# A change to a kernel

A Trainium2 kernel in raw Bass. Each change is traced through the code before it is run; then its result is given, and at the end why.

## The inputs

From the reference program:

~~~python
kernel_name = 'mk_decoder_postln_d1_seqx_r4_4ea1a5'
~~~

The reference program's inputs, by name, type and shape:

~~~text
x: float32 [4, 512, 512]
ctx_1024: float32 [4, 512, 256]
L0_attn_Wq: float32 [512, 1024]
L0_attn_Wk: float32 [512, 1024]
L0_attn_Wv: float32 [512, 2048]
L0_attn_Wg: float32 [512, 2048]
L0_attn_Ws: float32 [512, 1024]
L0_attn_Wo: float32 [2048, 512]
L0_attn_g_norm_weight: float32 [128]
L0_xattn_Wq: float32 [128, 256]
L0_xattn_bq: float32 [128]
L0_xattn_Wk: float32 [128, 256]
L0_xattn_bk: float32 [128]
L0_ffn_w_gate: float32 [2048, 512]
L0_ffn_w_up: float32 [2048, 512]
L0_ffn_w_down: float32 [512, 2048]
~~~

## The kernel

This version passes the check below. Parts that the changes do not touch are left out, as marked.

~~~python
import numpy as np
from contextlib import ExitStack
import concourse.bass as bass
from concourse import mybir
F = mybir.dt.float32
R = mybir.dt.float32r
BF = mybir.dt.bfloat16
ALU = mybir.AluOpType
ACT = mybir.ActivationFunctionType
AX = mybir.AxisListType
NB, T, D = 4, 512, 512
NHP = 8
TOK = NB * T
EPS = 1e-5
MAGIC = 12582912.0
FF = 2048
class Program:
    ENGINES = ("sync", "tensor", "vector", "scalar", "gpsimd")
    def __init__(self, nc, ctx):
        self.nc, self.ctx = nc, ctx
        self.queue = {e: [] for e in self.ENGINES}
        self.sem, self.count, self.seen = {}, {}, {}
    def wait(self, e, *tokens):
        for t in tokens:
            if t is None:
                continue
            name, value = t
            if self.seen.get((e, name), 0) < value:
                self.seen[(e, name)] = value
                sem = self.sem[name]
                self.queue[e].append(lambda eng, sem=sem, value=value: eng.wait_ge(sem, value))
    def emit(self, e, fn, sig=None, by=1):
        if sig is None:
            self.queue[e].append(lambda eng: fn(eng))
            return None
        if sig not in self.sem:
            self.sem[sig] = self.ctx.enter_context(self.nc.semaphore(sig))
            self.count[sig] = 0
        self.count[sig] += by
        sem = self.sem[sig]
        self.queue[e].append(lambda eng: fn(eng).then_inc(sem, by))
        return (sig, self.count[sig])
    def dma(self, e, out, in_, sig):
        return self.emit(e, lambda eng: eng.dma_start(out, in_), sig, 16)
    def play(self):
        with self.nc.Block() as block:
            for e in self.ENGINES:
                def run(eng, e=e):
                    for fn in self.queue[e]:
                        fn(eng)
                {"sync": block.sync, "tensor": block.tensor, "vector": block.vector,
                 "scalar": block.scalar, "gpsimd": block.gpsimd}[e](run)
class Bank:
    def __init__(self, ap):
        self.ap, self.free = ap, []
def build(nc, x, xT, Wq, Wk, Wv, Wg, Ws, Wo, gw, cT, xWqT, xbq, xWkT, xbk, wgT, wuT, wdT, cst, out,
          NSTEP=32):
    with ExitStack() as top:
        p = Program(nc, top)
        wait, emit, dma = p.wait, p.emit, p.dma
        def sb(name, shape, dt=F, ctx=top):
            return ctx.enter_context(nc.sbuf_tensor(name, shape, dt))
        banks = [Bank(top.enter_context(nc.psum_tensor(f"bank{i}", [128, 512], F))) for i in range(8)]
        turn = [0]
        def take():
            b = banks[turn[0] % 8]
            turn[0] += 1
            wait("tensor", *b.free)
            b.free = []
            return b
        def mm(o, l, r, start, stop, sig=None):
            return emit("tensor", lambda e: e.matmul(o, l, r, start=start, stop=stop), sig)
        def tp(o, i, idn, sig=None):
            return emit("tensor", lambda e: e.transpose(o, i, idn), sig)
        def act(o, i, f, sig=None, **k):
            return emit("scalar", lambda e: e.activation(o, i, f, **k), sig)
        def tt(e, o, a, b, op, sig=None):
            return emit(e, lambda g: g.tensor_tensor(o, a, b, op), sig)
        def ts(e, o, a, s1, s2, op0, op1=None, sig=None):
            if op1 is None:
                return emit(e, lambda g: g.tensor_scalar(o, a, s1, s2, op0), sig)
            return emit(e, lambda g: g.tensor_scalar(o, a, s1, s2, op0, op1), sig)
        def stt(o, a, s, b, op0, op1, sig=None):
            return emit("vector", lambda g: g.scalar_tensor_tensor(o, a, s, b, op0, op1), sig)
        def copy(e, o, i, sig=None):
            if e == "scalar":
                return act(o, i, ACT.Copy, sig)
            return emit(e, lambda g: g.tensor_copy(o, i), sig)
        def memset(e, o, v, sig=None):
            return emit(e, lambda g: g.memset(o, v), sig)
        Y = sb("Y", [128, 16, 512])
        C = sb("C", [128, 5, 128])
        half = sb("half", [128, 17])
        ws = sb("ws", [128, 3, 4])
        pt = sb("pt", [128, 3, 8])
        scratch = nc.dram_tensor("w3_scratch", (3, 128, 8192), BF).ap()
        IDN, ONE = C[:, 0, :], C[:, 2, :]
        c_in = dma("sync", C[:], cst.rearrange("a p n -> p a n"), "const_in")
        A = ExitStack()
# ... lines 100 to 103 left out
        RAW = sb("RAW", [128, 2, 1024], F, A)
        BW = sb("BW", [128, 1024], BF, A)
        Woh = sb("Woh", [128, 2, 512], R, A)
        Wol = sb("Wol", [128, 2, 512], R, A)
        QB = sb("QB", [128, 2, 4, 2, 128], F, A)
        KT = sb("KT", [128, 512], F, A)
        ET = sb("ET", [128, 2, 512], F, A)
        V = sb("V", [128, 2, 4, 256], F, A)
        U = sb("U", [128, 2, 4, 256], F, A)
        Kt = sb("Kt", [128, 3, 128], F, A)
        Et = sb("Et", [128, 4, 128], F, A)
        HK = sb("HK", [128, 3, 128], F, A)
        HV = sb("HV", [128, 3, 256], F, A)
        ZT = sb("ZT", [128, 512], F, A)
        OKN = sb("OKN", [128, 512], F, A)
        WB = sb("WB", [128, 4, 2, 128], F, A)
        AM = sb("AM", [128, 4, 2, 128], F, A)
        OG = sb("OG", [128, 4, 2, 128], F, A)
# ... lines 122 to 126 left out
        MB = C[:, 1:2, :].broadcast_to([128, 4, 128])
        wait("vector", c_in)
        m_half = memset("vector", half[:, 0:16], -0.5, "half_made")
        m_mg = memset("vector", half[:, 16:17], MAGIC, "half_made")
# ... lines 131 to 138 left out
        def split(dst_h, dst_l, raw, ready, free_dst, slot, name, lo="gpsimd"):
            wait("scalar", *ready, *free_dst)
            h = act(dst_h, raw, ACT.Copy, name + "_hi")
            wait(lo, *ready, h, *free_dst)
            l = tt(lo, dst_l, raw, dst_h, ALU.subtract, name + "_lo_" + lo)
            raw_free[slot] = l
            return l
        def load(parts, n, slot):
            wait("sync", raw_free.get(slot))
            ready = [dma("sync", dst(slots[slot][:, 0:n]), src, f"raw{slot}_in") for dst, src in parts]
            return slot, slots[slot][:, 0:n], [ready[-1]]
        tasks, issued, loaded, fetched = [], [], {}, [0]
        def fetch(key, parts, n, slot=None):
            if slot is not None:
                return load(parts, n, slot)
            at = tasks.index(key)
            for k in tasks[len(issued):at + 2]:
                loaded[k] = load(*chunks[k], len(issued) % 2)
                issued.append(k)
            assert issued.index(key) == at == fetched[0]
            fetched[0] += 1
            return loaded[key]
        def load_x(b, where=(None, None), lo="gpsimd"):
            for hc in range(2):
                cs = slice(2 * hc, 2 * hc + 2)
                slot, raw, ready = load([(lambda r: r.rearrange("p (c t) -> p c t", c=2),
                                          x_raw[:, cs, b * T:(b + 1) * T])], 1024, where[hc])
                l = split(XTh[:, cs, b * T:(b + 1) * T], XTl[:, cs, b * T:(b + 1) * T],
                          raw.rearrange("p (c t) -> p c t", c=2), ready, [], slot, "x", lo)
            x_ready.append(l)
        w_ready, w_free = {}, {"Q": [], "K": [], "S": [], "VG": [], "WO": []}
        WOFF = {"Q": 0, "K": 128, "S": 256, "VG": 384}
        wd = {k: w.rearrange("(c p) n -> p c n", p=128) for k, w in
              {"Q": Wq, "K": Wk, "S": Ws, "V": Wv, "G": Wg}.items()}
        def load_w(hp, kind, where=(None, None), lo="gpsimd"):
# ... lines 174 to 186 left out
            else:
                slot, raw, ready = fetch((kind, hp), *chunks[kind, hp], where[0])
                v = raw.rearrange("p (h n) -> p h n", h=2)
                wait("vector", *ready, gw_in)
                g = ts("vector", v, v, gwc[:, 0:1], 0.5, ALU.mult, ALU.mult, "wo_scaled")
                w_ready[kind, hp] = split(Woh[:], Wol[:], v, [g], w_free["WO"], slot, "w", lo)
        wsrc = [w.rearrange("(c p) n -> p c n", p=128) for w in (wgT, wuT, wdT)]
        chunks = {}
        for hp in range(NHP):
# ... lines 196 to 215 left out
        for n in range(1, NSTEP - 1):
# ... lines 217 to 220 left out
            elif n % 4 == 2:
                tasks += [("Q", hp + 1), ("K", hp + 1), ("S", hp + 1)] * (hp + 1 < NHP) + f() \
                    + [("VG", hp + 1, 0), ("VG", hp + 1, 1)] * (hp + 1 < NHP) + f()
# ... lines 224 to 227 left out
        def passes(o, lh, ll, rh, rl, n, sig):
            tok = None
            k = 0
            for c in range(n):
                for a, b in ((lh, rh), (lh, rl), (ll, rh)):
                    k += 1
                    tok = mm(o, a(c), b(c), k == 1, k == 3 * n, sig if k == 3 * n else None)
            return tok
        def project(s):
            hp, b, par = s.hp, s.b, s.par
            ts_ = slice(b * T, (b + 1) * T)
            for kind in ("Q", "K", "S"):
                o = WOFF[kind]
                bk = take()
                wait("tensor", x_ready[b], w_ready[kind, hp])
                t = passes(bk.ap[:], lambda c: Wh[:, c, o:o + 128], lambda c: Wl[:, c, o:o + 128],
                           lambda c: XTh[:, c, ts_], lambda c: XTl[:, c, ts_], 4, "proj_" + kind)
                w_free[kind] = [t]
                if kind == "Q":
                    pv = bk.ap[:].rearrange("p (i t) -> p i t", i=4)
                    wait("scalar", t, z_qb, s.before2 and s.before2.ok_done)
                    q0 = act(QB[0:64, par, :, 0, :], pv[0:64], ACT.Copy, "q_evac", scale=0.125)
                    s.q_done = act(QB[64:128, par, :, 1, :], pv[64:128], ACT.Copy, "q_evac", scale=0.125)
                    bk.free = [s.q_done]
                elif kind == "K":
                    wait("scalar", t, s.before and s.before.a_done, s.before and s.before.tr1_done)
                    s.k_done = copy("scalar", KT[:], bk.ap[:], "k_evac")
                    bk.free = [s.k_done]
                else:
                    wait("vector", t, s.before2 and s.before2.a2_done, s.before2 and s.before2.z_made)
                    cl = ts("vector", ET[:, par, :], bk.ap[:], -32.0, 32.0, ALU.max, ALU.min, "s_clip")
                    bk.free = [cl]
# ... lines 260 to 462 left out
        def ternary():
            for k in range(3):
                for j in range(8):
                    key = ("F", 0, k, j)
                    slot, raw, ready = fetch(key, *chunks[key])
                    wait("scalar", *ready)
                    ab = raw_free[slot] = act(raw, raw, ACT.Abs, "w3_abs", accum_out=pt[:, k, j:j + 1])
                    yield
# ... lines 471 to 473 left out
            b = take()
            wait("tensor", t)
            t = mm(b.ap[:, 0:3], ONE, ws[:, :, 3], True, True, "w3_total")
            wait("vector", t)
# ... lines 478 to 484 left out
            for k in range(3):
                for j in range(8):
                    key = ("F", 1, k, j)
                    slot, raw, ready = fetch(key, *chunks[key])
                    wait("gpsimd", *ready, m)
                    c1 = ts("gpsimd", raw, raw, ws[:, k, 0:1], ws[:, k, 2:3], ALU.min, ALU.max, "w3_clip")
                    wait("scalar", c1, m, m_mg)
                    c2 = act(raw, raw, ACT.Identity, "w3_round", scale=ws[:, k, 1:2], bias=half[:, 16:17])
                    wait("gpsimd", c2, stored[-1] if stored else None)
                    c3 = raw_free[slot] = ts("gpsimd", BW[:], raw, -MAGIC, 1.0, ALU.add, ALU.mult, "w3_made")
                    wait("gpsimd", c3)
                    stored.append(dma("gpsimd", scratch[k][:, 1024 * j:1024 * j + 1024], BW[:], "w3_store"))
                    yield
# ... lines 498 to 507 left out
        y_in = [dma("sync", Y[:, 4 * b:4 * b + 4, :], x[b].rearrange("(i p) d -> p i d", p=128), f"y_in{b}")
                for b in range(NB)]
        wait("vector", *(raw_free[k] for k in ("AM", "OG", "V", "U")))
        wait("scalar", *(raw_free[k] for k in ("AM", "OG", "V", "U")))
        steps = []
# ... lines 513 to 521 left out
        def go(g, k=1):
            for _ in range(k):
                next(g, None)
        tern = ternary()
        go(steps[0].pr, 7)
        for n, s in enumerate(steps[:-1]):
# ... lines 528 to 541 left out
            if n:
                go(steps[n - 1].at)
            go(nx)
# ... lines 545 to 548 left out
            if n:
# ... lines 550 to 552 left out
        s1 = steps[-1]
        W3 = sb("W3", [128, 3, 8192], BF)
        XI = sb("XI", [128, 4, 512])
        X1h = sb("X1h", [128, 4, 512], R)
        X1l = sb("X1l", [128, 4, 512], R)
        CH, CL = X1h[:, 0:2], X1l[:, 0:2]
        XH = sb("XH", [128, 2, 2, 128], R)
        XL = sb("XL", [128, 2, 2, 128], R)
        QK = sb("QK", [128, 2, 2, 512], R)
        ATh = sb("ATh", [128, 4, 512], R)
        ATl = sb("ATl", [128, 4, 512], R)
        XB = sb("XB", [128, 2])
        xs = sb("xs", [128, 4, 4])
        st = sb("st", [128, 4, 6])
        mv = sb("mv", [128, 4, 2])
        rs = sb("rs", [128, 4])
        ax = sb("ax", [128, 2, 5, 4])
        XQ = sb("XQ", [128, 4, 512], BF)
        XT = sb("XT", [128, 2, 4, 512], BF)
        HR = sb("HR", [128, 2, 128], R)
        IDB = sb("IDB", [128, 128], BF)
# ... lines 574 to 576 left out
        fs = sb("fs", [128, 2, 12])
        TG = sb("TG", [128, 2, 512])
        HS = sb("HS", [128, 2, 512])
# ... lines 580 to 582 left out
        H2 = sb("H2", [128, 2048])
        HQ = sb("HQ", [128, 2048], BF)
        HT = sb("HT", [128, 16, 128], BF)
        WG = W3[:, 0, :].rearrange("p (c n) -> p c n", c=4)
        WU = W3[:, 1, :].rearrange("p (c n) -> p c n", c=4)
        WD = W3[:, 2, :].rearrange("p (c n) -> p c n", c=16)
        for e in ("sync", "scalar", "vector"):
            wait(e, w_free["VG"][0], *raw_free.values(), stored[-1])
        XW = XI[:, 2:3, :].rearrange("p a (k c d) -> p (a k) c d", k=2, c=2)
        xw_in = dma("sync", XW[:, 0], xWqT.rearrange("(c p) n -> p c n", p=128), "xw_in")
# ... lines 593 to 595 left out
        prev = {}
        w3_in = []
        def norm(b, name, ready):
            wait("vector", *ready)
            for i in range(4):
                t = emit("vector", lambda e, i=i: e.bn_stats(st[:, i, :], Y[:, 4 * b + i, :]), name + "_stats")
            wait("vector", t)
            for i in range(4):
                t = emit("vector", lambda e, i=i: e.bn_aggr(mv[:, i, :], st[:, i, :]), name + "_aggr")
            wait("vector", t)
            t = ts("vector", rs[:], mv[:, :, 1], EPS, None, ALU.add, None, name + "_var")
            wait("gpsimd", t)
            t = tt("gpsimd", rs[:], rs[:], half[:, 0:4], ALU.pow, name + "_rstd")
            wait("vector", t)
            for i in range(4):
                t = ts("vector", Y[:, 4 * b + i, :], Y[:, 4 * b + i, :], mv[:, i, 0:1], rs[:, i:i + 1],
                       ALU.subtract, ALU.mult, name + "_applied")
            return t
        def cross(b):
            wait("sync", prev.get("xq"))
            cin = dma("sync", XI[:, 0:2], cT.rearrange("(c p) t -> p c t", p=128)[:, :, b * T:(b + 1) * T], "ctx_in")
            if b == 0:
# ... lines 618 to 621 left out
                for k in range(3):
                    w3_in.append(dma("sync", W3[:, k, :], scratch[k], f"w3_in{k}"))
            wait("scalar", cin, prev.get("xm"))
            ch = act(CH, XI[:, 0:2], ACT.Copy, "ctx_hi")
            wait("vector", ch, prev.get("xm"))
            cl = tt("vector", CL, XI[:, 0:2], CH, ALU.subtract, "ctx_lo")
            yield
            wait("tensor", cl, prev["xw"])
            for k in range(2):
                bk = take()
                t = passes(bk.ap[:], lambda c: XH[:, k, c, :], lambda c: XL[:, k, c, :],
                           lambda c: CH[:, c, :], lambda c: CL[:, c, :], 2, "qk_proj")
                wait("scalar", t, xb_in, prev.get("energy"))
                h = act(QK[:, k, 0, :], bk.ap[:], ACT.Identity, "qk_hi", bias=XB[:, k:k + 1])
                wait("vector", h, prev.get("energy"), xb_in)
                l = stt(QK[:, k, 1, :], bk.ap[:], XB[:, k:k + 1], QK[:, k, 0, :], ALU.add, ALU.subtract, "qk_lo")
                bk.free = [l]
            proj = t
            yield
            for i in range(4):
                bk = take()
                n = slice(128 * i, 128 * i + 128)
                wait("tensor", l)
                for k, (a, c) in enumerate(((0, 0), (0, 1), (1, 0))):
                    t = mm(bk.ap[:], QK[:, 0, a, n], QK[:, 1, c, :], k == 0, k == 2, "energy")
                wait("vector", t)
                m = emit("vector", lambda e, bk=bk, i=i: e.tensor_reduce(xs[:, i, 0:1], bk.ap[:], AX.X, ALU.max), "e_max")
                wait("vector", m)
                m = ts("vector", xs[:, i, 1:2], xs[:, i, 0:1], -1.0, None, ALU.mult, None, "e_max")
                wait("scalar", m, cl)
                ex = act(XI[:, i, :], bk.ap[:], ACT.Exp, "e_exp2", bias=xs[:, i, 1:2], accum_out=xs[:, i, 2:3])
                bk.free = [ex]
                wait("vector", ex)
                r = emit("vector", lambda e, i=i: e.reciprocal(xs[:, i, 3:4], xs[:, i, 2:3]), "e_recip")
                wait("vector", r)
                at = ts("vector", XI[:, i, :], XI[:, i, :], xs[:, i, 3:4], None, ALU.mult, None, "att_made")
                if i == 1:
                    yield
            prev["energy"] = t
            n1 = norm(b, "n1", [steps[28 + b].y_add if NSTEP == 32 else s1.y_add, y_in[b], prev.get("n2")])
            yield
            for c in range(4):
                bk = take()
                wait("tensor", at)
                for i in range(4):
                    tu = tp(bk.ap[:, 128 * i:128 * i + 128], XI[:, i, 128 * c:128 * c + 128], IDN, "att_turned")
                wait("scalar", tu, prev.get("xm"))
                h = act(ATh[:, c, :], bk.ap[:], ACT.Copy, "att_hi")
                wait("vector", h)
                al = tt("vector", ATl[:, c, :], bk.ap[:], ATh[:, c, :], ALU.subtract, "att_lo")
                bk.free = [al]
            yield
            for c in range(4):
                bk = take()
                wait("tensor", n1)
# ... lines 677 to 683 left out
            yield
            wait("tensor", x1l, al)
            ready = []
            for i in range(4):
# ... lines 688 to 691 left out
                wait("vector", t)
# ... lines 693 to 695 left out
                ready.append(a)
                if i == 1:
                    yield
            prev["xm"] = t
            yield
            n2 = prev["n2"] = norm(b, "n2", ready)
            q = ax[:, b % 2]
            wait("vector", n2)
            t = emit("vector", lambda e: e.tensor_reduce(q[:, 0, :], Y[:, 4 * b:4 * b + 4, :], AX.X, ALU.max,
                                                         apply_absolute_value=True), "x_absmax")
            wait("vector", t)
# ... lines 707 to 718 left out
            wait("vector", t, prev.get("xq_turned"))
            t = prev["xq"] = ts("vector", XQ[:], XI[:], -MAGIC, 127.0, ALU.add, ALU.min, "xq_made")
            yield
            for k in range(2):
                bk = take()
                wait("tensor", prev["xq"], hr)
                v = bk.ap[:].bitcast(BF).rearrange("p (c t) -> p c t", c=2)
                for c in range(2):
                    for i in range(4):
                        t = tp(v[:, c, 128 * i:128 * i + 128], XQ[:, i, 256 * k + 128 * c:256 * k + 128 * c + 128],
                               IDB[:], "xq_turned")
                wait("scalar", t, gate_done.get(b - 2))
                e = act(XT[:, b % 2, 2 * k:2 * k + 2, :], v, ACT.Copy, "xt_evac")
# ... lines 732 to 735 left out
        gate_done, xt_ready = {}, {}
        s1.y_prev = steps[-5].y_add if NSTEP > 4 else None
        cr = cross(0)
# ... lines 739 to 748 left out
        go(cr)
        go(s1.at)
        go(cr)
# ... lines 752 to 755 left out
        for e in ("scalar", "vector", "gpsimd"):
            wait(e, s1.ott, s1.og_done, s1.wb_done)
        hr = act(HR[:], C[:, 3:5, :], ACT.Copy, "had_made")
        hr = act(IDB[:], IDN, ACT.Copy, "had_made")
        go(s1.at)
        for e in ("scalar", "vector", "gpsimd"):
            wait(e, s1.y_mm)
        go(cr)
        go(cr)
        h_made, turned, turned2, had, had2, h1_done, h2_done, hq_done, ht_done, down = ({} for _ in range(10))
        split1, split2 = {}, {}
        h_turned = {}
        def gate(n):
            i, q = divmod(n, 4)
            b, k = i // 4, n % 2
            xt, xscales = xt_ready[b]
            bg, bu = take(), take()
            wait("tensor", xt, *w3_in)
            for w, bk, nm in ((WG, bg, "gate"), (WU, bu, "up")):
                for c in range(4):
                    t = mm(bk.ap[:], XT[:, b % 2, c, 128 * (i % 4):128 * (i % 4) + 128],
                           w[:, c, 512 * q:512 * q + 512], c == 0, c == 3, nm)
                if nm == "gate":
                    tg = t
            gate_done[b] = t
            wait("scalar", tg, xscales, h_made.get(n - 2))
            th = act(TG[:, k, :], bg.ap[:], ACT.Tanh, "gate_tanh", scale=ax[:, b % 2, 2, i % 4:i % 4 + 1])
            wait("vector", th)
            a = stt(TG[:, k, :], TG[:, k, :], 1.0, bg.ap[:], ALU.add, ALU.mult, "gate_act")
            bg.free = [a]
            wait("vector", a, t, h_turned.get(n - 2))
            h_made[n] = tt("vector", HS[:, k, :], TG[:, k, :], bu.ap[:], ALU.mult, "h_made")
            bu.free = [h_made[n]]
        def turn_blocks(n, src, ready, k, read, name):
            bt = take()
            wait("tensor", ready)
            for c in range(4):
                t = tp(bt.ap[:, 128 * c:128 * c + 128], src[:, 128 * c:128 * c + 128], IDN, name)
            wait("scalar", t, read)
            h = act(SPh[:, k, :], bt.ap[:], ACT.Copy, "sp_hi")
            wait("vector", h, read)
            l = tt("vector", SPl[:, k, :], bt.ap[:], SPh[:, k, :], ALU.subtract, "sp_lo")
            bt.free = [l]
            return t, l
        def spread(k, ready, which, name):
            bh = take()
            wait("tensor", ready, hr)
            for c in range(4):
                o = slice(128 * c, 128 * c + 128)
                mm(bh.ap[:, o], SPh[:, k, o], HR[:, which, :], True, False)
                t = mm(bh.ap[:, o], SPl[:, k, o], HR[:, which, :], False, True, name)
            return bh, t
        def turn1(n):
            h_turned[n], split1[n] = turn_blocks(n, HS[:, n % 2, :], h_made[n], n % 2, had.get(n - 2), "h_turned")
        def had1(n):
            i, q = divmod(n, 4)
            bh, had[n] = spread(n % 2, split1[n], 0, "had")
            wait("scalar", had[n], turned2.get(4 * i - 5))
            e = act(H1[:, i % 2, :].rearrange("p (j k r) -> p k j r", j=16, k=16)[:, 4 * q:4 * q + 4],
                    bh.ap[:].rearrange("p (k j r) -> p k j r", k=4, j=16), ACT.Copy, "h1_evac")
            bh.free = [e]
            h1_done[i] = e
        def turn2(n):
            i, q = divmod(n, 4)
            turned2[n], split2[n] = turn_blocks(n, H1[:, i % 2, 512 * q:512 * q + 512], h1_done[i], 2 + n % 2,
                                         had2.get(n - 2), "h1_turned")
        def had_2(n):
            i, q = divmod(n, 4)
            bh, had2[n] = spread(2 + n % 2, split2[n], 1, "had2")
            wait("scalar", had2[n], hq_done.get(i - 1))
            e = act(H2[:, 512 * q:512 * q + 512], bh.ap[:], ACT.Copy, "h2_evac")
            bh.free = [e]
            wait("vector", e)
            h2_done[n] = emit("vector", lambda g: g.tensor_reduce(
                fs[:, i % 2, q:q + 1], H2[:, 512 * q:512 * q + 512], AX.X, ALU.max, apply_absolute_value=True), "h_absmax")
        def quantise(i):
            f = fs[:, i % 2]
            b = i // 4
            wait("vector", h2_done[4 * i + 3])
            t = emit("vector", lambda g: g.tensor_reduce(f[:, 4:5], f[:, 0:4], AX.X, ALU.max), "h_scale")
            c0 = 1.0 / np.sqrt(np.float32(FF))
            t = ts("vector", f[:, 5:6], ax[:, b % 2, 4, i % 4:i % 4 + 1], float(c0), None, ALU.mult, None, "h_scale")
            wait("vector", t)
            t = tt("vector", f[:, 6:7], f[:, 4:5], f[:, 5:6], ALU.mult, "h_scale")
            wait("vector", t)
            t = ts("vector", f[:, 6:7], f[:, 6:7], EPS, 1.0 / 128, ALU.max, ALU.mult, "h_scale")
            wait("vector", t)
            t = emit("vector", lambda g: g.reciprocal(f[:, 7:8], f[:, 6:7]), "h_scale")
            wait("vector", t)
            t = tt("vector", f[:, 8:9], f[:, 7:8], f[:, 5:6], ALU.mult, "h_scale")
            ts("vector", f[:, 9:10], f[:, 6:7], ws[:, 2, 0:1], None, ALU.mult, None, "h_scale")
            wait("scalar", t)
            t = act(H2[:], H2[:], ACT.Identity, "h_round", scale=f[:, 8:9], bias=half[:, 16:17])
            wait("vector", t, ht_done.get(i - 1))
            hq_done[i] = ts("vector", HQ[:], H2[:], -MAGIC, 127.0, ALU.add, ALU.min, "hq_made")
        def turn_q(i):
            for k in range(2):
                bk = take()
                wait("tensor", hq_done[i])
                v = bk.ap[:].bitcast(BF).rearrange("p (c t) -> p c t", c=8)
                for c in range(8):
                    t = tp(v[:, c, :], HQ[:, 1024 * k + 128 * c:1024 * k + 128 * c + 128], IDB[:], "hq_turned")
                e_ = "scalar" if k == 0 else "vector"
                wait(e_, t, down.get(i - 1))
                h_turned["q", i, k] = copy(e_, HT[:, 8 * k:8 * k + 8, :], v, f"hq_evac{k}")
                bk.free = [h_turned["q", i, k]]
            ht_done[i] = t
        def down_y(i):
            f = fs[:, i % 2]
            bk = take()
            wait("tensor", h_turned["q", i, 0], h_turned["q", i, 1])
            for j in range(16):
                t = mm(bk.ap[:], HT[:, j, :], WD[:, j, :], j == 0, j == 15, "down")
            down[i] = t
            wait("vector", t)
            y = Y[:, i, :]
            a = stt(y, bk.ap[:], f[:, 9:10], y, ALU.mult, ALU.add, "ffn_add")
            bk.free = [a]
            k = i % 2
            wait("vector", a)
            t = emit("vector", lambda g: g.bn_stats(st3[:, k, :], y), "n3_stats")
            wait("vector", t)
            t = emit("vector", lambda g: g.bn_aggr(mv3[:, k, :], st3[:, k, :]), "n3_aggr")
            wait("vector", t)
            t = ts("vector", rs3[:, k:k + 1], mv3[:, k, 1:2], EPS, None, ALU.add, None, "n3_var")
            wait("gpsimd", t)
            n3[i] = tt("gpsimd", rs3[:, k:k + 1], rs3[:, k:k + 1], half[:, 0:1], ALU.pow, "n3_rstd")
        def store(i):
            k = i % 2
            y = Y[:, i, :]
            wait("vector", n3[i])
            t = ts("vector", y, y, mv3[:, k, 0:1], rs3[:, k:k + 1], ALU.subtract, ALU.mult, "n3_applied")
            wait("sync", t)
            outs.append(dma("sync", out[i // 4, 128 * (i % 4):128 * (i % 4) + 128, :], y, "out"))
        n3, outs = {}, []
        WHEN = {1: 1, 2: 1, 3: 1, 4: 1, 5: 1, 6: 1, 7: 1, 8: 1, 9: 1, 13: 1}
        for n in range(64 + 15):
# ... lines 893 to 896 left out
            if 0 <= n - 1 < 64:
                turn1(n - 1)
            if 0 <= n - 6 < 64:
                turn2(n - 6)
            if 0 <= n - 2 < 64:
                had1(n - 2)
            if 0 <= n - 7 < 64:
                had_2(n - 7)
                if (n - 7) % 4 == 3:
                    quantise((n - 7) // 4)
            if n < 48:
                go(cr, WHEN.get(n % 16, 0))
            if n % 4 == 0 and 0 <= (n - 12) // 4 < 16:
                turn_q((n - 12) // 4)
            if n % 4 == 1 and 0 <= (n - 13) // 4 < 16:
                down_y((n - 13) // 4)
            if n % 4 == 2 and 0 <= (n - 14) // 4 < 16:
                store((n - 14) // 4)
        wait("sync", outs[-1])
        p.play()
def constants():
    i = np.arange(128)
    bits = lambda n: np.array([[1 - 2 * (bin(a & b).count("1") & 1) for b in range(n)] for a in range(n)])
    return np.stack([np.eye(128), i[None, :] >= i[:, None], np.ones((128, 128)), bits(128),
                     np.kron(bits(16), np.eye(8))]).astype(np.float32)
def kernel(**inputs):
# ... lines 923 to 931 left out
        cT=turn(a["ctx_1024"].reshape(TOK, 256)),
# ... lines 933 to 936 left out
    aps = {k: nc.dram_tensor(k, v.shape, mybir.dt.from_np(v.dtype), kind="ExternalInput").ap()
           for k, v in arrays.items()}
    aps["out"] = nc.dram_tensor("out", (NB, T, D), F, kind="ExternalOutput").ap()
# ... lines 940 to 943 left out
~~~

## The check

Each version is built for the chip and then run in the instruction-level simulator with its race detector on. The run must end, and the outputs must be finite and agree with the reference within bounds. A version can fail by a data race, a semaphore race, a deadlock, NaN or inf, wrong values, a read of memory that it has not written, or a refusal by the build. The simulator fills memory that was never written with NaN and refuses most reads of bytes that still belong to an earlier tile.

## Change 1, to the kernel above

~~~diff
--- before.py
+++ after.py
@@ -220,7 +220,7 @@
                 tasks += f() + [("WO", hp)] + f()
             elif n % 4 == 2:
                 tasks += [("Q", hp + 1), ("K", hp + 1), ("S", hp + 1)] * (hp + 1 < NHP) + f() \
-                    + [("VG", hp + 1, 0), ("VG", hp + 1, 1)] * (hp + 1 < NHP) + f()
+                    + [("VG", hp + 1, 0), ("VG", hp + 1, 1)] * (hp + 1 < NHP)
             else:
                 tasks += f() + f()
         class Step:
@@ -486,10 +486,10 @@
                 for j in range(8):
                     key = ("F", 1, k, j)
                     slot, raw, ready = fetch(key, *chunks[key])
-                    wait("gpsimd", *ready, m)
-                    c1 = ts("gpsimd", raw, raw, ws[:, k, 0:1], ws[:, k, 2:3], ALU.min, ALU.max, "w3_clip")
-                    wait("scalar", c1, m, m_mg)
-                    c2 = act(raw, raw, ACT.Identity, "w3_round", scale=ws[:, k, 1:2], bias=half[:, 16:17])
+                    wait("scalar", *ready, m, m_mg)
+                    c1 = act(raw, raw, ACT.Identity, "w3_round", scale=ws[:, k, 1:2], bias=half[:, 16:17])
+                    wait("gpsimd", c1)
+                    c2 = ts("gpsimd", raw, raw, MAGIC - 1.0, MAGIC + 1.0, ALU.max, ALU.min, "w3_clip")
                     wait("gpsimd", c2, stored[-1] if stored else None)
                     c3 = raw_free[slot] = ts("gpsimd", BW[:], raw, -MAGIC, 1.0, ALU.add, ALU.mult, "w3_made")
                     wait("gpsimd", c3)
@@ -539,14 +539,14 @@
             if n:
                 go(tern)
             go(s.at)
+            go(nx)
             if n:
                 go(steps[n - 1].at)
-            go(nx)
             go(s.at)
             go(nx)
             go(s.at)
             go(nx)
-            if n:
+            if n and n % 4 != 2:
                 go(tern)
         go(tern, 99)
         A.close()
@@ -567,20 +567,21 @@
         mv = sb("mv", [128, 4, 2])
         rs = sb("rs", [128, 4])
         ax = sb("ax", [128, 2, 5, 4])
-        XQ = sb("XQ", [128, 4, 512], BF)
-        XT = sb("XT", [128, 2, 4, 512], BF)
+        XQ01 = C[:, 1:5, :].rearrange("p a n -> p (a n)").bitcast(BF).rearrange("p (i d) -> p i d", i=2)
+        XQ23 = XI[:, 0, :].bitcast(BF).rearrange("p (i d) -> p i d", i=2)
+        XT = sb("XT", [128, 4, 512], BF)
+        UB = sb("UB", [128, 512])
         HR = sb("HR", [128, 2, 128], R)
         IDB = sb("IDB", [128, 128], BF)
         st3 = sb("st3", [128, 2, 6])
         mv3 = sb("mv3", [128, 2, 2])
         rs3 = sb("rs3", [128, 2])
         fs = sb("fs", [128, 2, 12])
-        TG = sb("TG", [128, 2, 512])
-        HS = sb("HS", [128, 2, 512])
+        HS = sb("HS", [128, 4, 512])
         SPh = sb("SPh", [128, 4, 512], R)
         SPl = sb("SPl", [128, 4, 512], R)
         H1 = sb("H1", [128, 2, 2048])
-        H2 = sb("H2", [128, 2048])
+        H2 = sb("H2", [128, 2, 2048])
         HQ = sb("HQ", [128, 2048], BF)
         HT = sb("HT", [128, 16, 128], BF)
         WG = W3[:, 0, :].rearrange("p (c n) -> p c n", c=4)
@@ -588,32 +589,29 @@
         WD = W3[:, 2, :].rearrange("p (c n) -> p c n", c=16)
         for e in ("sync", "scalar", "vector"):
             wait(e, w_free["VG"][0], *raw_free.values(), stored[-1])
-        XW = XI[:, 2:3, :].rearrange("p a (k c d) -> p (a k) c d", k=2, c=2)
+        XW = XI[:, 0:1, :].rearrange("p a (k c d) -> p (a k) c d", k=2, c=2)
         xw_in = dma("sync", XW[:, 0], xWqT.rearrange("(c p) n -> p c n", p=128), "xw_in")
         xw_in = dma("sync", XW[:, 1], xWkT.rearrange("(c p) n -> p c n", p=128), "xw_in")
         xb_in = dma("sync", XB[:, 0:1], xbq.rearrange("(p a) -> p a", a=1), "xb_in")
         xb_in = dma("sync", XB[:, 1:2], xbk.rearrange("(p a) -> p a", a=1), "xb_in")
         prev = {}
         w3_in = []
-        def norm(b, name, ready):
+        def centre(b, i, name, ready):
             wait("vector", *ready)
-            for i in range(4):
-                t = emit("vector", lambda e, i=i: e.bn_stats(st[:, i, :], Y[:, 4 * b + i, :]), name + "_stats")
-            wait("vector", t)
-            for i in range(4):
-                t = emit("vector", lambda e, i=i: e.bn_aggr(mv[:, i, :], st[:, i, :]), name + "_aggr")
-            wait("vector", t)
-            t = ts("vector", rs[:], mv[:, :, 1], EPS, None, ALU.add, None, name + "_var")
+            t = emit("vector", lambda e: e.bn_stats(st[:, i, :], Y[:, 4 * b + i, :]), name + "_stats")
+            wait("vector", t)
+            t = emit("vector", lambda e: e.bn_aggr(mv[:, i, :], st[:, i, :]), name + "_aggr")
+            wait("vector", t)
+            t = ts("vector", rs[:, i:i + 1], mv[:, i, 1:2], EPS, None, ALU.add, None, name + "_var")
             wait("gpsimd", t)
-            t = tt("gpsimd", rs[:], rs[:], half[:, 0:4], ALU.pow, name + "_rstd")
-            wait("vector", t)
-            for i in range(4):
-                t = ts("vector", Y[:, 4 * b + i, :], Y[:, 4 * b + i, :], mv[:, i, 0:1], rs[:, i:i + 1],
-                       ALU.subtract, ALU.mult, name + "_applied")
-            return t
+            return tt("gpsimd", rs[:, i:i + 1], rs[:, i:i + 1], half[:, 0:1], ALU.pow, name + "_rstd")
+        def normalise(b, i, name, ready):
+            y = Y[:, 4 * b + i, :]
+            wait("vector", ready)
+            return ts("vector", y, y, mv[:, i, 0:1], rs[:, i:i + 1], ALU.subtract, ALU.mult, name + "_applied")
         def cross(b):
             wait("sync", prev.get("xq"))
-            cin = dma("sync", XI[:, 0:2], cT.rearrange("(c p) t -> p c t", p=128)[:, :, b * T:(b + 1) * T], "ctx_in")
+            cin = dma("sync", XI[:, 2:4], cT.rearrange("(c p) t -> p c t", p=128)[:, :, b * T:(b + 1) * T], "ctx_in")
             if b == 0:
                 wait("scalar", xw_in)
                 h = act(XH[:], XW, ACT.Copy, "xw_hi")
@@ -622,11 +620,15 @@
                 for k in range(3):
                     w3_in.append(dma("sync", W3[:, k, :], scratch[k], f"w3_in{k}"))
             wait("scalar", cin, prev.get("xm"))
-            ch = act(CH, XI[:, 0:2], ACT.Copy, "ctx_hi")
-            wait("vector", ch, prev.get("xm"))
-            cl = tt("vector", CL, XI[:, 0:2], CH, ALU.subtract, "ctx_lo")
+            ch = act(CH, XI[:, 2:4], ACT.Copy, "ctx_hi")
+            lo = "vector" if b == 0 else "gpsimd"
+            wait(lo, ch, prev.get("xm"))
+            cl = tt(lo, CL, XI[:, 2:4], CH, ALU.subtract, "ctx_lo" if b == 0 else "ctx_lo_g")
+            y_done = [steps[28 + b].y_add if NSTEP == 32 else s1.y_add, y_in[b], prev.get("n2")]
+            rst = [centre(b, i, "n1", y_done) for i in (0, 1)]
             yield
             wait("tensor", cl, prev["xw"])
+            ls = []
             for k in range(2):
                 bk = take()
                 t = passes(bk.ap[:], lambda c: XH[:, k, c, :], lambda c: XL[:, k, c, :],
@@ -637,7 +639,17 @@
                 l = stt(QK[:, k, 1, :], bk.ap[:], XB[:, k:k + 1], QK[:, k, 0, :], ALU.add, ALU.subtract, "qk_lo")
                 bk.free = [l]
             proj = t
-            yield
+            rst += [centre(b, i, "n1", y_done) for i in (2, 3)]
+            yield
+            exps = []
+            def scale_rows():
+                for i, ex in exps:
+                    wait("vector", ex)
+                    r = emit("vector", lambda e, i=i: e.reciprocal(xs[:, i, 3:4], xs[:, i, 2:3]), "e_recip")
+                    wait("vector", r)
+                    prev["att"] = ts("vector", XI[:, i, :], XI[:, i, :], xs[:, i, 3:4], None, ALU.mult, None,
+                                     "att_made")
+                exps.clear()
             for i in range(4):
                 bk = take()
                 n = slice(128 * i, 128 * i + 128)
@@ -645,24 +657,26 @@
                 for k, (a, c) in enumerate(((0, 0), (0, 1), (1, 0))):
                     t = mm(bk.ap[:], QK[:, 0, a, n], QK[:, 1, c, :], k == 0, k == 2, "energy")
                 wait("vector", t)
-                m = emit("vector", lambda e, bk=bk, i=i: e.tensor_reduce(xs[:, i, 0:1], bk.ap[:], AX.X, ALU.max), "e_max")
-                wait("vector", m)
-                m = ts("vector", xs[:, i, 1:2], xs[:, i, 0:1], -1.0, None, ALU.mult, None, "e_max")
-                wait("scalar", m, cl)
+                m = emit("vector", lambda e, bk=bk, i=i: e.tensor_reduce(xs[:, i, 1:2], bk.ap[:], AX.X, ALU.max,
+                                                                         negate=True), "e_max")
+                wait("scalar", m, cl, prev["xw"], prev.get("xq_turned"))
                 ex = act(XI[:, i, :], bk.ap[:], ACT.Exp, "e_exp2", bias=xs[:, i, 1:2], accum_out=xs[:, i, 2:3])
                 bk.free = [ex]
-                wait("vector", ex)
-                r = emit("vector", lambda e, i=i: e.reciprocal(xs[:, i, 3:4], xs[:, i, 2:3]), "e_recip")
-                wait("vector", r)
-                at = ts("vector", XI[:, i, :], XI[:, i, :], xs[:, i, 3:4], None, ALU.mult, None, "att_made")
+                if i == 2:
+                    scale_rows()
+                exps.append((i, ex))
                 if i == 1:
+                    n1 = [normalise(b, i, "n1", rst[i]) for i in (0, 1)]
                     yield
             prev["energy"] = t
-            n1 = norm(b, "n1", [steps[28 + b].y_add if NSTEP == 32 else s1.y_add, y_in[b], prev.get("n2")])
-            yield
+            n1 += [normalise(b, i, "n1", rst[i]) for i in (2, 3)]
+            yield
+            scale_rows()
+            if b:
+                yield
             for c in range(4):
                 bk = take()
-                wait("tensor", at)
+                wait("tensor", prev["att"])
                 for i in range(4):
                     tu = tp(bk.ap[:, 128 * i:128 * i + 128], XI[:, i, 128 * c:128 * c + 128], IDN, "att_turned")
                 wait("scalar", tu, prev.get("xm"))
@@ -670,10 +684,11 @@
                 wait("vector", h)
                 al = tt("vector", ATl[:, c, :], bk.ap[:], ATh[:, c, :], ALU.subtract, "att_lo")
                 bk.free = [al]
-            yield
+                if c % 2:
+                    yield
             for c in range(4):
                 bk = take()
-                wait("tensor", n1)
+                wait("tensor", *n1)
                 for i in range(4):
                     t = tp(bk.ap[:, 128 * i:128 * i + 128], Y[:, 4 * b + i, 128 * c:128 * c + 128], IDN, "x1_turned")
                 wait("scalar", t, proj)
@@ -681,29 +696,31 @@
                 wait("vector", h, proj)
                 x1l = tt("vector", X1l[:, c, :], bk.ap[:], X1h[:, c, :], ALU.subtract, "x1_lo")
                 bk.free = [x1l]
-            yield
+                if c % 2:
+                    yield
             wait("tensor", x1l, al)
-            ready = []
+            q = ax[:, b % 2]
+            def finish(i, r):
+                t = normalise(b, i, "n2", r)
+                wait("vector", t)
+                return emit("vector", lambda e: e.tensor_reduce(q[:, 0, i:i + 1], Y[:, 4 * b + i, :], AX.X, ALU.max,
+                                                                apply_absolute_value=True), "x_absmax")
             for i in range(4):
                 bk = take()
                 o = slice(128 * i, 128 * i + 128)
                 t = passes(bk.ap[:], lambda c: X1h[:, c, o], lambda c: X1l[:, c, o],
                            lambda c: ATh[:, c, :], lambda c: ATl[:, c, :], 4, "xm")
+                if i:
+                    finish(i - 1, r)
                 wait("vector", t)
                 y = Y[:, 4 * b + i, :]
                 a = tt("vector", y, y, bk.ap[:], ALU.add, "xm_add")
                 bk.free = [a]
-                ready.append(a)
-                if i == 1:
-                    yield
+                r = centre(b, i, "n2", [a])
+                yield
             prev["xm"] = t
-            yield
-            n2 = prev["n2"] = norm(b, "n2", ready)
-            q = ax[:, b % 2]
+            n2 = prev["n2"] = finish(3, r)
             wait("vector", n2)
-            t = emit("vector", lambda e: e.tensor_reduce(q[:, 0, :], Y[:, 4 * b:4 * b + 4, :], AX.X, ALU.max,
-                                                         apply_absolute_value=True), "x_absmax")
-            wait("vector", t)
             t = ts("vector", q[:, 0, :], q[:, 0, :], EPS, 1.0 / 128, ALU.max, ALU.mult, "x_absmax")
             wait("vector", t)
             r = emit("vector", lambda e: e.reciprocal(q[:, 1, :], q[:, 0, :]), "x_scale")
@@ -716,8 +733,11 @@
             for i in range(4):
                 t = act(XI[:, i, :], Y[:, 4 * b + i, :], ACT.Identity, "x_round", scale=q[:, 1, i:i + 1],
                         bias=half[:, 16:17])
-            wait("vector", t, prev.get("xq_turned"))
-            t = prev["xq"] = ts("vector", XQ[:], XI[:], -MAGIC, 127.0, ALU.add, ALU.min, "xq_made")
+            yield
+            wait("vector", t, hr, prev.get("xq_turned"))
+            t = ts("vector", XQ01, XI[:, 0:2], -MAGIC, 127.0, ALU.add, ALU.min, "xq_made")
+            wait("vector", t)
+            prev["xq"] = ts("vector", XQ23, XI[:, 2:4], -MAGIC, 127.0, ALU.add, ALU.min, "xq_made")
             yield
             for k in range(2):
                 bk = take()
@@ -725,10 +745,10 @@
                 v = bk.ap[:].bitcast(BF).rearrange("p (c t) -> p c t", c=2)
                 for c in range(2):
                     for i in range(4):
-                        t = tp(v[:, c, 128 * i:128 * i + 128], XQ[:, i, 256 * k + 128 * c:256 * k + 128 * c + 128],
+                        t = tp(v[:, c, 128 * i:128 * i + 128], (XQ01, XQ23)[i // 2][:, i % 2, 256 * k + 128 * c:256 * k + 128 * c + 128],
                                IDB[:], "xq_turned")
-                wait("scalar", t, gate_done.get(b - 2))
-                e = act(XT[:, b % 2, 2 * k:2 * k + 2, :], v, ACT.Copy, "xt_evac")
+                wait("scalar", t, gate_done.get(b - 1))
+                e = act(XT[:, 2 * k:2 * k + 2, :], v, ACT.Copy, "xt_evac")
                 bk.free = [e]
             prev["xq_turned"] = t
             xt_ready[b] = e, xscales
@@ -746,46 +766,49 @@
         go(cr)
         go(s1.at)
         go(steps[-2].at)
-        go(cr)
+        go(cr, 1)
         go(s1.at)
-        go(cr)
+        go(cr, 3)
         go(s1.at)
         go(cr)
         go(cr)
         go(s1.at)
+        go(cr, 2)
         for e in ("scalar", "vector", "gpsimd"):
             wait(e, s1.ott, s1.og_done, s1.wb_done)
         hr = act(HR[:], C[:, 3:5, :], ACT.Copy, "had_made")
-        hr = act(IDB[:], IDN, ACT.Copy, "had_made")
+        go(cr)
         go(s1.at)
         for e in ("scalar", "vector", "gpsimd"):
             wait(e, s1.y_mm)
-        go(cr)
-        go(cr)
+        hr = act(IDB[:], IDN, ACT.Copy, "had_made")
+        go(cr, 2)
         h_made, turned, turned2, had, had2, h1_done, h2_done, hq_done, ht_done, down = ({} for _ in range(10))
         split1, split2 = {}, {}
-        h_turned = {}
+        h_turned, h_round, f_made = {}, {}, {}
         def gate(n):
             i, q = divmod(n, 4)
-            b, k = i // 4, n % 2
+            b, k = i // 4, n % 4
             xt, xscales = xt_ready[b]
             bg, bu = take(), take()
             wait("tensor", xt, *w3_in)
             for w, bk, nm in ((WG, bg, "gate"), (WU, bu, "up")):
                 for c in range(4):
-                    t = mm(bk.ap[:], XT[:, b % 2, c, 128 * (i % 4):128 * (i % 4) + 128],
+                    t = mm(bk.ap[:], XT[:, c, 128 * (i % 4):128 * (i % 4) + 128],
                            w[:, c, 512 * q:512 * q + 512], c == 0, c == 3, nm)
                 if nm == "gate":
                     tg = t
             gate_done[b] = t
-            wait("scalar", tg, xscales, h_made.get(n - 2))
-            th = act(TG[:, k, :], bg.ap[:], ACT.Tanh, "gate_tanh", scale=ax[:, b % 2, 2, i % 4:i % 4 + 1])
+            wait("scalar", tg, xscales, h_turned.get(n - 4))
+            th = act(HS[:, k, :], bg.ap[:], ACT.Tanh, "gate_tanh", scale=ax[:, b % 2, 2, i % 4:i % 4 + 1])
             wait("vector", th)
-            a = stt(TG[:, k, :], TG[:, k, :], 1.0, bg.ap[:], ALU.add, ALU.mult, "gate_act")
+            a = stt(HS[:, k, :], HS[:, k, :], 1.0, bg.ap[:], ALU.add, ALU.mult, "gate_act")
             bg.free = [a]
-            wait("vector", a, t, h_turned.get(n - 2))
-            h_made[n] = tt("vector", HS[:, k, :], TG[:, k, :], bu.ap[:], ALU.mult, "h_made")
-            bu.free = [h_made[n]]
+            wait("scalar", t, h_made.get(n - 1))
+            u = copy("scalar", UB[:], bu.ap[:], "up_evac")
+            bu.free = [u]
+            wait("gpsimd", a, u)
+            h_made[n] = tt("gpsimd", HS[:, k, :], HS[:, k, :], UB[:], ALU.mult, "h_made")
         def turn_blocks(n, src, ready, k, read, name):
             bt = take()
             wait("tensor", ready)
@@ -806,7 +829,7 @@
                 t = mm(bh.ap[:, o], SPl[:, k, o], HR[:, which, :], False, True, name)
             return bh, t
         def turn1(n):
-            h_turned[n], split1[n] = turn_blocks(n, HS[:, n % 2, :], h_made[n], n % 2, had.get(n - 2), "h_turned")
+            h_turned[n], split1[n] = turn_blocks(n, HS[:, n % 4, :], h_made[n], n % 2, had.get(n - 2), "h_turned")
         def had1(n):
             i, q = divmod(n, 4)
             bh, had[n] = spread(n % 2, split1[n], 0, "had")
@@ -822,12 +845,12 @@
         def had_2(n):
             i, q = divmod(n, 4)
             bh, had2[n] = spread(2 + n % 2, split2[n], 1, "had2")
-            wait("scalar", had2[n], hq_done.get(i - 1))
-            e = act(H2[:, 512 * q:512 * q + 512], bh.ap[:], ACT.Copy, "h2_evac")
+            wait("scalar", had2[n], hq_done.get(i - 2))
+            e = act(H2[:, i % 2, 512 * q:512 * q + 512], bh.ap[:], ACT.Copy, "h2_evac")
             bh.free = [e]
             wait("vector", e)
             h2_done[n] = emit("vector", lambda g: g.tensor_reduce(
-                fs[:, i % 2, q:q + 1], H2[:, 512 * q:512 * q + 512], AX.X, ALU.max, apply_absolute_value=True), "h_absmax")
+                fs[:, i % 2, q:q + 1], H2[:, i % 2, 512 * q:512 * q + 512], AX.X, ALU.max, apply_absolute_value=True), "h_absmax")
         def quantise(i):
             f = fs[:, i % 2]
             b = i // 4
@@ -843,11 +866,15 @@
             t = emit("vector", lambda g: g.reciprocal(f[:, 7:8], f[:, 6:7]), "h_scale")
             wait("vector", t)
             t = tt("vector", f[:, 8:9], f[:, 7:8], f[:, 5:6], ALU.mult, "h_scale")
-            ts("vector", f[:, 9:10], f[:, 6:7], ws[:, 2, 0:1], None, ALU.mult, None, "h_scale")
+            f_made[i] = ts("vector", f[:, 9:10], f[:, 6:7], ws[:, 2, 0:1], None, ALU.mult, None, "h_scale")
             wait("scalar", t)
-            t = act(H2[:], H2[:], ACT.Identity, "h_round", scale=f[:, 8:9], bias=half[:, 16:17])
-            wait("vector", t, ht_done.get(i - 1))
-            hq_done[i] = ts("vector", HQ[:], H2[:], -MAGIC, 127.0, ALU.add, ALU.min, "hq_made")
+            for k in range(2):
+                h = H2[:, i % 2, 1024 * k:1024 * k + 1024]
+                t = act(h, h, ACT.Identity, "h_round", scale=f[:, 8:9], bias=half[:, 16:17])
+            h_round[i] = t
+        def clamp(i):
+            wait("vector", h_round[i], ht_done.get(i - 1))
+            hq_done[i] = ts("vector", HQ[:], H2[:, i % 2], -MAGIC, 127.0, ALU.add, ALU.min, "hq_made")
         def turn_q(i):
             for k in range(2):
                 bk = take()
@@ -855,7 +882,7 @@
                 v = bk.ap[:].bitcast(BF).rearrange("p (c t) -> p c t", c=8)
                 for c in range(8):
                     t = tp(v[:, c, :], HQ[:, 1024 * k + 128 * c:1024 * k + 128 * c + 128], IDB[:], "hq_turned")
-                e_ = "scalar" if k == 0 else "vector"
+                e_ = "scalar"
                 wait(e_, t, down.get(i - 1))
                 h_turned["q", i, k] = copy(e_, HT[:, 8 * k:8 * k + 8, :], v, f"hq_evac{k}")
                 bk.free = [h_turned["q", i, k]]
@@ -867,7 +894,7 @@
             for j in range(16):
                 t = mm(bk.ap[:], HT[:, j, :], WD[:, j, :], j == 0, j == 15, "down")
             down[i] = t
-            wait("vector", t)
+            wait("vector", t, f_made[i])
             y = Y[:, i, :]
             a = stt(y, bk.ap[:], f[:, 9:10], y, ALU.mult, ALU.add, "ffn_add")
             bk.free = [a]
@@ -888,30 +915,31 @@
             wait("sync", t)
             outs.append(dma("sync", out[i // 4, 128 * (i % 4):128 * (i % 4) + 128, :], y, "out"))
         n3, outs = {}, []
-        WHEN = {1: 1, 2: 1, 3: 1, 4: 1, 5: 1, 6: 1, 7: 1, 8: 1, 9: 1, 13: 1}
-        for n in range(64 + 15):
+        for n in range(64 + 17):
             if n % 16 == 0 and n // 16 < NB - 1:
                 cr = cross(n // 16 + 1)
             if n < 64:
                 gate(n)
+            if 0 <= n - 6 < 64:
+                turn2(n - 6)
             if 0 <= n - 1 < 64:
                 turn1(n - 1)
-            if 0 <= n - 6 < 64:
-                turn2(n - 6)
+            if 0 <= n - 7 < 64:
+                had_2(n - 7)
             if 0 <= n - 2 < 64:
                 had1(n - 2)
-            if 0 <= n - 7 < 64:
-                had_2(n - 7)
-                if (n - 7) % 4 == 3:
-                    quantise((n - 7) // 4)
+            if n % 4 == 0 and 0 <= (n - 12) // 4 < 16:
+                clamp((n - 12) // 4)
             if n < 48:
-                go(cr, WHEN.get(n % 16, 0))
-            if n % 4 == 0 and 0 <= (n - 12) // 4 < 16:
-                turn_q((n - 12) // 4)
+                go(cr)
+            if n % 4 == 3 and 0 <= (n - 11) // 4 < 16:
+                quantise((n - 11) // 4)
             if n % 4 == 1 and 0 <= (n - 13) // 4 < 16:
-                down_y((n - 13) // 4)
+                turn_q((n - 13) // 4)
             if n % 4 == 2 and 0 <= (n - 14) // 4 < 16:
-                store((n - 14) // 4)
+                down_y((n - 14) // 4)
+            if n % 4 == 3 and 0 <= (n - 15) // 4 < 16:
+                store((n - 15) // 4)
         wait("sync", outs[-1])
         p.play()
 def constants():
~~~

### Trace

1. The diff, in order.
   - `tasks`: one `f()` goes where `n % 4 == 2`.
   - `ternary`: round, then clip. Touches `raw`, `w3_clip`, `w3_round`.
   - Main loop: `go(nx)` moves up; `go(tern)` becomes conditional.
   - Buffers: `XQ` becomes views of `C[:, 1:5]` and `XI[:, 0]`. `XT` halves, `TG` goes, `UB` comes, `HS` and `H2` double.
   - `norm` splits into `centre` and `normalise`; `cin` moves to `XI[:, 2:4]` and `XW` to `XI[:, 0:1]`.
   - `cross`: more yields, `scale_rows`, `finish`.
   - Prologue: more `go(cr)`; the `IDB` copy moves below the `y_mm` wait, while the `HR` copy stays above it.
   - `gate`, `had_2`, `quantise`/`clamp`, `turn_q`, `down_y` and the final schedule.

2. Ternary arithmetic. Rounding yields MAGIC + round(raw*scale). Clamping to MAGIC-1 and MAGIC+1 and subtracting MAGIC gives -1, 0 or 1, as clip-then-round did. `wait("gpsimd", c1)` follows the scalar write, and `w3_clip` and `w3_round` keep one engine each. Sound.

3. Task order. Is any F task lost? n = 1..30 gives up to 60 `f()` slots, less 8 for n = 2, 6, ..., 30, so 52 for 48 chunks. `go(tern)` is skipped for the same n, and `go(tern, 99)` drains. The fetches in `project` and the step code are partly left out, so their order against `assert issued.index(key) == at` is not followed further.

4. Yields in `cross`. For b = 0: 1 after n1 centres 0 and 1, 2 after qk, 3 at energy i == 1, 4 after energy, 5-6 att, 7-8 x1, 9-12 xm, 13 x_round, 14 xq. That is 15 segments. For b >= 1 there is one more, 16, matching `go(cr)` at n = 0..15, 16..31 and 32..47. Gate 16 therefore finds `xt_ready[1]`. The old version had 10 segments and 7 printed calls, so 3 lie in left-out lines; the new has 12 printed, and 12 + 3 = 15.

5. `XQ` aliases. `C[:, 1:5]` is 4*128*4 = 2048 bytes, 2 x 512 bf16. `XQ23` overwrites `XI[:, 0]` after `wait("vector", t)` on the instruction that read `XI[:, 0:2]`. `hr` in segment 14 is the `IDB` token, later on `had_made` than the `HR` read of `C[:, 3:5]`; `vector` has also waited on `s1.y_mm`. The next `cin` waits `prev["xq"]`, and exp waits `xq_turned` before writing `XI[:, 0]`. Ordered.

6. FFN. `XT` is rewritten after `gate_done.get(b - 1)`, and gate 15 is emitted before the last `go(cr)`. `HS` slot n % 4 waits `h_turned.get(n - 4)`. `UB` waits `h_made.get(n - 1)`, and gpsimd touches only SBUF. `H2` waits `hq_done.get(i - 2)`: `clamp(i - 2)` is at n = 4i+4, `had_2(4i)` at 4i+7. Quantise, clamp, turn, down and store stand at 11, 12, 13, 14, 15 + 4i. Each named token is emitted before its wait, so no cycle appears here.

7. Space, in bytes per partition. Top: 32768 + 2560 + 68 + 48 + 96 = 35540. `W3` through `ATl`: 49152 + 3*8192 + 2*2048 + 8192 + 2*8192 = 102400. `XB` to `ax`: 376. `XT` 4096, `UB` 2048, `HR` 1024, `IDB` 256, small ones 168; `HS`, `SPh`, `SPl` 24576; `H1`, `H2` 32768; `HQ`, `HT` 8192. Total 211444. The Trainium skill gives about 208 KiB usable on trn2, which leaves about 1,400, more than rounding of the small tensors takes.

8. Lifetimes over `A`. `A.close()` precedes these allocations, yet `s1.at` still runs, so new buffers lie over step `s1`'s old ones. From the base of `A`, rounding aside: `XB`..`ax` 102400-102776, `XT` to 106872, `UB` to 108920, `HR` 108920-109944, `IDB` to 110200. Formerly `XQ` and the larger `XT` put `HR` at about 115064. Does the move place `HR` on something `s1` still reads?

9. Which A-buffers lie there? `RAW`, `BW`, `Woh`, `Wol`, `QB` follow one another, but four lines before them are left out. The passing version bounds the place, if allocation is in stack order. It wrote `xs`, `st`, `mv` and `rs` (up to about 102616) and all of `ATl` before the `y_mm` wait, so `Woh` starts no lower than that, unless it lies wholly below `ATl`'s bytes, which the sizes before it make implausible. It wrote `HR` from about 115064 before that wait too, so `Wol` ends no higher, unless the pair lies wholly above `HR`'s bytes, which the sizes before it make implausible. `Woh` and `Wol` are 8192 together, so the pair starts at s between about 102616 and 106872 and ends between about 110808 and 115064. For every such s, about 108920-109944 lies inside it. A width of 896 for `Wh` and `Wl` would give s = 104448, with the small buffers in `BW`, whose last reader `stored[-1]` is already waited for.

10. What orders `HR` against the output projection? Before it: `wait(e, s1.ott, s1.og_done, s1.wb_done)` on scalar, vector and gpsimd. Those names concern `OG`, its transposes and `WB`, not the weights. After it come `go(cr)`, `go(s1.at)` and then `wait(e, s1.y_mm)`. By its name and place, `y_mm` is the product that reads `Woh` and `Wol`. The scalar `act(HR[:], ...)` thus needs no completion from those matmuls. The engines are unsynchronised except through semaphores, as the Trainium skill states, so the scalar write can meet the tensor reads. `IDB`, in the same range, was moved below the `y_mm` wait; `HR` was not. If the reads come later, they also see Hadamard entries in place of weights.

11. Remaining places. `XT` and `UB` also lie over this range, but are first written after the `y_mm` wait. `centre` at segment 1 writes `st`, `mv` and `rs` earlier than before, after vector's wait on `stored[-1]` and `raw_free`, which covers `BW`. `HS` and later buffers wait likewise.

12. Weighing. Arithmetic, yield counts, aliases and space close. What remains is `HR`, moved down by the shrunken buffers onto the output weights of the last step and written ahead of the `y_mm` wait. Some layout lines are unseen, but the bounds from the printed lines cover the range. The forecast is an unordered write against tensor reads.

Verdict before the run: it fails with a data race (chance of passing: 24 in 100).

### Result

The version failed with a data race.

~~~text
RaceCondition: Single-core race (core 0)
WRITE(HR) without proper synchronization with prior op READ(Wol) which is PE instruction #5619, but this WRITE is only synchronized with PE instructions through #5593.
Prior Instruction I-6966 :  PE Matmult out=[dt.float32@bank7_set:[[512, 128], [1, 512]]] in=[dt.float32r@Wol_set:[[1024, 128], [1, 512]], dt.float32r@OTh_set:[[1024, 128], [1, 128]]] start_tensor_calc=False stop_tensor_calc=False tile_size=(128, 128) tile_position=(0, 0) 
Current Instruction I-16162 : ACT Activation wait:S[w_evac]>=64 out=[dt.float32r@HR_set:[[256, 128], [1, 256]]] in=[dt.float32@C_set+384:[[640, 128], [1, 256]], 0, 1, 0] func=ActivationFunctionType.Copy  update:S[had_made]++1
~~~

## Trying a fix

Step 10 found it: the `HR` write, `had_made`, is ordered only through PE #5593, while #5619 still reads `Wol`. The repair must put the scalar copy behind `s1.y_mm`. The existing wait already guards `IDB`, so `HR` belongs beside it; no other printed early write needs moving.

~~~diff
--- before.py
+++ after.py
@@ -777,9 +777,9 @@
         for e in ("scalar", "vector", "gpsimd"):
             wait(e, s1.ott, s1.og_done, s1.wb_done)
-        hr = act(HR[:], C[:, 3:5, :], ACT.Copy, "had_made")
         go(cr)
         go(s1.at)
         for e in ("scalar", "vector", "gpsimd"):
             wait(e, s1.y_mm)
+        hr = act(HR[:], C[:, 3:5, :], ACT.Copy, "had_made")
         hr = act(IDB[:], IDN, ACT.Copy, "had_made")
         go(cr, 2)
~~~

Scalar now waits for `s1.y_mm` before either write over `Wol`. Segment 13, the `go(cr)` passed over, never reads `hr`; segment 14 waits on the later `IDB` token before overwriting `C[:, 1:5]`. Counts and space stay unchanged. `ax`, now written before that wait, likely lies over `BW`, whose last read is covered. A second race hidden by the first remains possible, but a pass is expected. Chance of passing: 85 in 100.

The patched version passed the check.

The run confirms in the simulator, not on a chip, that no race is left once both copies stand behind `wait(e, s1.y_mm)`. The patch cures the fault. It gives up only the overlap of the `HR` copy with segment 13 of `cross` and the last part of step `s1`. That `ax` lies over `BW` rested on left-out lines; the pass does not show the address. No other printed place needs mending.

## Why change 1 failed

The deciding rule comes from the Trainium skill's overview: engines synchronise only through semaphores. The `HR` copy stood ahead of the `y_mm` wait in the passing kernel too. There the address protected it: at about 115064 from the base of `A`, `HR` likely lay beyond `Wol`, though part of the layout is left out. On a chip, Hadamard values written before the read completes could serve as output weights. Not run on a chip.

The trace in hindsight. The forecast was right. Step 10 decided it, on the address from steps 8 and 9. Recounted, 108920, 115064 and the total of 211444 bytes hold, rounding aside, as do the 15 and 16 segments of step 4.

Step 9 rested on left-out lines: its bounds assume stack order, and its figure s = 104448 assumes a width of 896. That figure puts `Wol` at 108544 to 112640, which agrees with the overlap reported. Step 10 took the meaning of `y_mm` from its name; the message confirms the unordered `Wol` read, and the pass of the patched version supports the name. The task order left open in step 3 is settled for the simulator by the patched version, which keeps that order.

To carry over. When a change resizes, adds, drops or reorders buffers allocated over a closed scope whose instructions may still be running, recompute the address of every later buffer. Check that each early write is ordered after every earlier read and write of the bytes it now covers, by a direct wait, through other waits or by an explicit drain.
